# A change to a kernel

A Trainium2 kernel in Tile. Each change is traced through the code before it is run; then its result is given, and at the end why.

## The reference

~~~python
import numpy as np
import jax
import jax.numpy as jnp
def _softmax(x, axis=-1):
    return jax.nn.softmax(x, axis=axis)
def _gelu(x):
    return jax.nn.gelu(x, approximate=True)
def _silu(x):
    return jax.nn.silu(x)
def _sigmoid(x):
    return jax.nn.sigmoid(x)
def _layernorm(x, axis=-1, eps=1e-05):
    m = jnp.mean(x, axis=axis, keepdims=True)
    v = jnp.var(x, axis=axis, keepdims=True)
    return (x - m) / jnp.sqrt(v + eps)
def _scatter_add(tgt, idx, src, axis=0):
    return tgt.at[idx].add(src)
def _segment_sum(src, seg, n):
    return jax.ops.segment_sum(src, seg, n)
kernel_name = 'mk_adaln_d1_jaxref_r4_ba4b26'
def setup_inputs(seed: int=0):
    np.random.seed(seed)
    _w = jnp.asarray
    def _L0_attn_setup():
        import jax, jax.numpy as jnp
        import numpy as np
        NUM_HEADS = 16
        key = jax.random.key(seed)
        k1, k2, k3, k4 = jax.random.split(key, 4)
        B, N, D = (4, 512, 256)
        inputs = jax.random.normal(k1, (B, N, D), dtype=jnp.float32)
        w_in = jax.random.normal(k2, (3 * D, D), dtype=jnp.float32) * D ** (-0.5)
        w_out = jax.random.normal(k3, (D, D), dtype=jnp.float32) * D ** (-0.5)
        b_out = jax.random.normal(k4, (D,), dtype=jnp.float32) * 0.02
        return {'inputs': inputs, 'w_in': w_in, 'w_out': w_out, 'b_out': b_out}
    _L0_attn_in = _L0_attn_setup()
    def _L0_ffn_setup():
        import jax, jax.numpy as jnp
        import numpy as np
        DIM = 256
        def _reference_tuple_inner(x, W_r, W_k, W_v, mu_r, mu_k):
            B, T, C = x.shape
            x_prev = jnp.concatenate([jnp.zeros((B, 1, C), x.dtype), x[:, :-1, :]], axis=1)
            xr = mu_r * x + (1.0 - mu_r) * x_prev
            xk = mu_k * x + (1.0 - mu_k) * x_prev
            r = jax.nn.sigmoid(jnp.einsum('btc,dc->btd', xr, W_r))
            k = jnp.einsum('btc,dc->btd', xk, W_k)
            k_act = jnp.square(jax.nn.relu(k))
            out = r * jnp.einsum('btc,dc->btd', k_act, W_v)
            new_state = x[:, -1, :]
            return (out, new_state)
        key = jax.random.key(seed)
        ks = jax.random.split(key, 6)
        B, T, C = (8, 512, DIM)
        x = jax.random.normal(ks[0], (B, T, C), dtype=jnp.float32)
        s = 1.0 / np.sqrt(C)
        W_r = jax.random.uniform(ks[1], (C, C), jnp.float32, -s, s)
        W_k = jax.random.uniform(ks[2], (C, C), jnp.float32, -s, s)
        W_v = jax.random.uniform(ks[3], (C, C), jnp.float32, -s, s)
        mu_r = jax.random.uniform(ks[4], (C,), jnp.float32)
        mu_k = jax.random.uniform(ks[5], (C,), jnp.float32)
        return {'x': x, 'W_r': W_r, 'W_k': W_k, 'W_v': W_v, 'mu_r': mu_r, 'mu_k': mu_k}
    _L0_ffn_in = _L0_ffn_setup()
    _L0_c = _w((lambda *s: np.random.randn(*s).astype(np.float32) * 0.05)(8, 256))
    _L0_wmod = _w((lambda *s: np.random.randn(*s).astype(np.float32) * 0.05)(256, 6 * 256) * 256 ** (-0.5))
    _d = {'L0_attn_inputs': _L0_attn_in['inputs'], 'L0_attn_w_in': _L0_attn_in['w_in'], 'L0_attn_w_out': _L0_attn_in['w_out'], 'L0_attn_b_out': _L0_attn_in['b_out'], 'L0_ffn_W_r': _L0_ffn_in['W_r'], 'L0_ffn_W_k': _L0_ffn_in['W_k'], 'L0_ffn_W_v': _L0_ffn_in['W_v'], 'L0_ffn_mu_r': _L0_ffn_in['mu_r'], 'L0_ffn_mu_k': _L0_ffn_in['mu_k'], 'L0_c': _L0_c, 'L0_wmod': _L0_wmod}
    _x0 = _d['L0_attn_inputs']
    _d['L0_attn_inputs'] = jax.random.normal(jax.random.fold_in(jax.random.key(seed), 1), (8, 1024, 256), dtype=_x0.dtype)
    del _x0
    return _d
def reference(L0_attn_inputs, L0_attn_w_in, L0_attn_w_out, L0_attn_b_out, L0_ffn_W_r, L0_ffn_W_k, L0_ffn_W_v, L0_ffn_mu_r, L0_ffn_mu_k, L0_c, L0_wmod):
    def _L0_attn_ref(inputs, w_in, w_out, b_out):
        import jax, jax.numpy as jnp
        import numpy as np
        NUM_HEADS = 16
        B, N, D = inputs.shape
        H = NUM_HEADS
        Hd = D // H
        qkv = jnp.einsum('bnd,ed->bne', inputs, w_in)
        q, k, v = jnp.split(qkv, 3, axis=-1)
        q = q.reshape(B, N, H, Hd).transpose(0, 2, 1, 3)
        k = k.reshape(B, N, H, Hd).transpose(0, 2, 1, 3)
        v = v.reshape(B, N, H, Hd).transpose(0, 2, 1, 3)
        scores = jnp.einsum('bhqd,bhkd->bhqk', q, k) * Hd ** (-0.5)
        causal = jnp.triu(jnp.ones((N, N), dtype=bool), k=1)
        scores = jnp.where(causal, -jnp.inf, scores)
        attn = jax.nn.softmax(scores, axis=-1)
        out = jnp.einsum('bhqk,bhkd->bhqd', attn, v)
        out = out.transpose(0, 2, 1, 3).reshape(B, N, D)
        return jnp.einsum('bnd,ed->bne', out, w_out) + b_out
    def _L0_ffn_ref(x, W_r, W_k, W_v, mu_r, mu_k):
        import jax, jax.numpy as jnp
        import numpy as np
        DIM = 256
        def _reference_tuple_inner(x, W_r, W_k, W_v, mu_r, mu_k):
            B, T, C = x.shape
            x_prev = jnp.concatenate([jnp.zeros((B, 1, C), x.dtype), x[:, :-1, :]], axis=1)
            xr = mu_r * x + (1.0 - mu_r) * x_prev
            xk = mu_k * x + (1.0 - mu_k) * x_prev
            r = jax.nn.sigmoid(jnp.einsum('btc,dc->btd', xr, W_r))
            k = jnp.einsum('btc,dc->btd', xk, W_k)
            k_act = jnp.square(jax.nn.relu(k))
            out = r * jnp.einsum('btc,dc->btd', k_act, W_v)
            new_state = x[:, -1, :]
            return (out, new_state)
        return _reference_tuple_inner(x, W_r, W_k, W_v, mu_r, mu_k)[0]
    x = L0_attn_inputs
    mod = (_silu(L0_c) @ L0_wmod).reshape(L0_c.shape[0], 6, 1, -1)
    sa, ca, ga, sb, cb, gb = (mod[:, 0], mod[:, 1], mod[:, 2], mod[:, 3], mod[:, 4], mod[:, 5])
    ga = (2 * (ga >= 0) - 1) * jnp.maximum(jnp.abs(ga), 0.25)
    gb = (2 * (gb >= 0) - 1) * jnp.maximum(jnp.abs(gb), 0.25)
    h = _layernorm(x, axis=-1) * (1 + ca) + sa
    x = x + ga * _L0_attn_ref(h, L0_attn_w_in, L0_attn_w_out, L0_attn_b_out)
    h = _layernorm(x, axis=-1) * (1 + cb) + sb
    x = x + gb * _L0_ffn_ref(h, L0_ffn_W_r, L0_ffn_W_k, L0_ffn_W_v, L0_ffn_mu_r, L0_ffn_mu_k)
    return x
_drawn_inputs = setup_inputs
def setup_inputs(seed=0):
    import zlib
    import numpy as np
    out = dict(_drawn_inputs(seed))
    spreads = {}
    factors = {'L0_attn_b_out': 25.454,
     'L0_ffn_W_r': 8.0,
     'L0_ffn_W_k': 3.02,
     'L0_ffn_W_v': 2.769,
     'L0_ffn_mu_r': 8.0,
     'L0_ffn_mu_k': 5.006}
    for name, (base, spread) in spreads.items():
        noise = np.random.default_rng([zlib.crc32(name.encode()), seed]).standard_normal(out[name].shape)
        drawn = base * np.exp(spread * noise) if base else spread * noise
        out[name] = jnp.asarray(drawn.astype(out[name].dtype))
    for name, factor in factors.items():
        out[name] = (out[name] * factor).astype(out[name].dtype)
    return out
~~~

## The kernel

This version passes the check below. Parts that the changes do not touch are left out, as marked.

~~~python
from contextlib import ExitStack
import concourse.bass as bass
import concourse.tile as tile
from concourse import mybir
from concourse.masks import make_identity
from concourse._compat import with_exitstack
F32 = mybir.dt.float32
AF = mybir.ActivationFunctionType
ALU = mybir.AluOpType
AX = mybir.AxisListType
PSUM = bass.MemoryType.PSUM
P = 128
B, N, D = 8, 1024, 256
H, HD = 16, 16
DC = D // P
CW = 512
NC = N // CW
NT = CW // P
HG = 4
NG = H // HG
ST = 32
SP = 8
EPS = 1e-5
SCALE = HD**-0.5
MASKED = -1e30
VW = H * (HD + 1) + ST - HD - 1
KEPT = 4
STEPS = {
    "a": [(0, 0, True)],
    "b": [(0, 3, True), (0, 1, True)],
    "c": [(0, 2, True), (1, 2, True)],
    "d": [(1, 3, True), (1, 1, True)],
    "e": [(1, 0, True)],
    **{i: [(1, i, False)] for i in range(NT)},
    "f": [(0, 1, True)],
    "g": [(0, 2, True), (0, 3, True)],
    "h": [(1, 1, True)],
    "i": [(1, 2, True), (1, 3, True)],
}
WHOLE = tuple(range(NT))
ORDER = ("a", "b", "c", "d", "e", *WHOLE)
ORDER_S = ("a", 0, "b", "e", "c", "d", 1, 2, 3)
FIRST, LAST = ("a", "f", "g"), ("e", "h", "i")
LAG = 9
PIECES = {0: NT, 1: 2 * NT}
GROUPS = {
    "c": (0, ("a", "b", "c"), True),
    "e": (1, ("c", "d", "e"), False),
    1: (1, (0, 1), False),
    3: (1, (2, 3), True),
}
GROUPS_APART = {
    "g": (0, FIRST, True),
    1: (1, (0, 1), False),
    3: (1, (2, 3), False),
    "i": (1, LAST, True),
}
@with_exitstack
def adaln_block(
    ctx: ExitStack,
    tc: tile.TileContext,
    x: bass.AP,
    wqk: bass.AP,
    wv: bass.AP,
    wo: bass.AP,
    b_out: bass.AP,
    w_r: bass.AP,
    w_k: bass.AP,
    w_v: bass.AP,
    mu_r: bass.AP,
    mu_k: bass.AP,
    cT: bass.AP,
    wmod: bass.AP,
    out: bass.AP,
):
    nc = tc.nc
    const = ctx.enter_context(tc.tile_pool(name="const", bufs=1))
    sb = ctx.enter_context(tc.tile_pool(name="sb", bufs=1))
    dram = ctx.enter_context(tc.tile_pool(name="dram", bufs=1, space=bass.MemoryType.DRAM))
    ps_t = ctx.enter_context(tc.tile_pool(name="ps_t", bufs=4, space=PSUM))
    ps_s = ctx.enter_context(tc.tile_pool(name="ps_s", bufs=2, space=PSUM))
    def bank(name):
        return ps_t.tile([P, CW], F32, tag="t", name=name)
    late = [False]
    def bank_apart(name):
        if late[0]:
            return ps_s.tile([P, 2, CW], F32, tag="s", name=name)[:, 0, :]
        return bank(name)
    issued = {}
    strict = [False]
    start = [False]
    class InOrder:
        def __init__(self, engine, always=False):
            self.engine, self.always = engine, always
        def __getattr__(self, name):
            f = getattr(self.engine, name)
            def g(*args, **kwargs):
                made = f(*args, **kwargs)
                if self.always or strict[0] or start[0]:
                    before = issued.get(id(self))
                    if before:
                        tc.add_manual_dep(
                            made.ins,
                            before.name,
                            mybir.DependencyInfo(
                                mybir.DependencyClass.NoSync, mybir.DependencyReason.DATA
                            ),
                            reason="in order",
                        )
                    issued[id(self)] = made.ins
                return made
            return g
    pe, dve, act = InOrder(nc.tensor, True), InOrder(nc.vector), InOrder(nc.scalar)
    pool, sync = InOrder(nc.gpsimd), InOrder(nc.sync)
    clock = [-1]
    due = []
    def later(f, steps=1, urgent=False):
        if strict[0]:
            due.append((clock[0] + steps, not urgent, f))
        else:
            f()
    def transfers():
        some = sorted((d for d in due if d[0] <= clock[0]), key=lambda d: d[1])
        due[:] = [d for d in due if d[0] > clock[0]]
        for _, _, f in some:
            f()
    A = {(b, c): {} for b in range(B) for c in range(NC)}
    G = [dict() for _ in range(B)]
    U = [dict() for _ in range(B * NG)]
    def tokens(ap, b, c):
        return ap[b, c * CW : (c + 1) * CW, :].rearrange("(t p) d -> p t d", p=P)
    def load_xa(b, c):
        place = dict(tag="xb", bufs=3) if (b, c) == (0, 1) else dict(tag="xa")
        A[b, c]["xa"] = sb.tile([P, NT, D], F32, name=f"xa{b}_{c}", **place)
        sync.dma_start(A[b, c]["xa"], tokens(x, b, c))
    load_xa(0, 0)
    def load(ap, cols, name):
        t = const.tile([P, DC, cols], F32, tag=name, name=name)
        sync.dma_start(t, ap.rearrange("(c p) e -> p c e", p=P))
        return t
    scT = load(cT, B, "scT")
    wm = []
    for n, k in enumerate((0, 1, 3, 4)):
        wm.append(sb.tile([P, DC, D], F32, tag="w", bufs=8, name=f"wm{n}"))
# ... lines 145 to 149 left out
    for c in range(DC):
        padded.append(
            sb.tile([P, 2 * H, ST], F32, tag="mix", bufs=2, name=f"padded{c}")
        )
    of_padded = wqk.rearrange("(c p) (h e) -> c p h e", p=P, e=ST)
    def load_padded(heads):
        for n in range(2):
            of = slice(n * H + heads.start, n * H + heads.stop)
            for c in range(DC):
                sync.dma_start(padded[c][:, of, :], of_padded[c, :, of, :])
# ... lines 160 to 166 left out
    wqk_sb = const.tile([P, DC, 2 * D], F32, tag="wqk_sb", name="wqk_sb")
    wv_sb = load(wv, D, "wv_sb")
    wgate = const.tile([P, DC, 2, D], F32, tag="wgate", name="wgate")
# ... lines 170 to 178 left out
    mus = const.tile([P, 2, DC], F32, tag="mus", name="mus")
    for n, mu in enumerate((mu_r, mu_k)):
        sync.dma_start(mus[:, n, :], mu.rearrange("(c p) -> p c", p=P))
    b_bc = const.tile([P, D], F32, tag="b_bc", name="b_bc")
    sync.dma_start(b_bc, b_out.partition_broadcast(P))
    ident = const.tile([P, P], F32, tag="ident", name="ident")
    make_identity(nc, ident)
    m_half = const.tile([P, NT], F32, tag="m_half", name="m_half")
    pool.memset(m_half, -0.5)
    q_of, k_of = [], []
    for u in range(KEPT):
        q_of.append(const.tile([P, N], F32, tag=f"q{u}", name=f"q{u}"))
        k_of.append(const.tile([P, N], F32, tag=f"k{u}", name=f"k{u}"))
    zero = const.tile([P, 1], F32, tag="zero", name="zero")
    one = const.tile([P, 1], F32, tag="one", name="one")
    pool.memset(zero, 0.0)
    pool.memset(one, 1.0)
    def clear_strips(u):
        act.copy(q_of[u], zero.to_broadcast([P, N]))
        act.copy(k_of[u], one.to_broadcast([P, N]))
    v_of = []
    for n in range(2 * NC):
        v_of.append(const.tile([P, NT, VW], F32, tag=f"v{n}", name=f"v{n}"))
    padded_of = [
        [
            [
                dram.tile([NC, 2 * HG, ST, CW], F32, tag=f"pad{m}{n}{half}", name=f"pad{m}{n}{half}")
# ... lines 206 to 211 left out
    def clear_dram(m, half):
        for n, of in enumerate((q_of[3], k_of[3])):
            for c in range(NC):
                sync.dma_start(padded_of[m][n][half][c, :, HD:, :], of[:, :CW])
    def clear_v(n):
        to = v_of[n].rearrange("p t e -> p (t e)")
        act.copy(to, one.to_broadcast([P, NT * VW]))
    def strips(t):
        return t.rearrange("(j s) n -> j s n", s=ST)
    def row_of(t):
        return strips(t)[:, HD, :]
    def v_tile(b, i):
        return v_of[(b * NC + i // NT) % (2 * NC)][:, i % NT]
    modT = const.tile([P, 4, DC, B], F32, tag="modT", name="modT")
    sg = const.tile([P, DC, B], F32, tag="sg", name="sg")
    def modulation(n0):
        pm = bank(f"pm{n0}")
        for n in (n0, n0 + 1):
            for f in range(DC):
                at = ((n - n0) * DC + f) * B
                for c in range(DC):
                    pe.matmul(
                        pm[:, at : at + B],
                        wm[n][:, c, f * P : (f + 1) * P],
                        scT[:, c, :],
                        start=(c == 0),
                        stop=(c == DC - 1),
                    )
        dve.tensor_copy(
            modT[:, n0 : n0 + 2].rearrange("p k f b -> p (k f b)"), pm[:, : 2 * DC * B]
        )
        dve.tensor_scalar_add(modT[:, n0 + 1], modT[:, n0 + 1], 1.0)
    SHIFT_A, SCALE_A, SHIFT_B, SCALE_B = range(4)
    gates_of = dram.tile([B, 2 * D], F32, tag="gates", name="gates")
    def gates():
# ... lines 247 to 255 left out
        both = sb.tile([B, 2, 2 * D], F32, tag="h", bufs=2, name="gates")
# ... lines 257 to 265 left out
    def rows_of_gates(b):
        G[b]["gates"] = sb.tile([P, 2 * D], F32, tag="gates", name=f"gates{b}")
        sync.dma_start(G[b]["gates"], gates_of[b, :].partition_broadcast(P))
    def fold(b, n):
        gate = G[b]["gates"]
        name, of = (("wo", wo_sb), ("wv", wfv_sb))[n]
        G[b][name] = sb.tile([P, DC, D], F32, tag=f"{name}b", bufs=2, name=f"{name}b{b}")
        for c in range(DC):
            pool.tensor_mul(G[b][name][:, c, :], of[:, c, :], gate[:, n * D : (n + 1) * D])
        if n == 0:
            G[b]["bias"] = sb.tile([P, D], F32, tag="biasb", bufs=2, name=f"biasb{b}")
            pool.tensor_mul(G[b]["bias"], b_bc, gate[:, :D])
    def statistics(xt, S, tag, half):
        if half == 0:
            S["st"] = sb.tile([P, NT, 6], F32, tag="st", bufs=2, name=f"st{tag}")
            S["mv"] = sb.tile([P, NT, 2], F32, tag="mv", bufs=2, name=f"mv{tag}")
            S["rs"] = sb.tile([P, NT], F32, tag="rs", bufs=2, name=f"rs{tag}")
            S["away"] = sb.tile([P, NT], F32, tag="away", bufs=2, name=f"away{tag}")
# ... lines 284 to 293 left out
    def normalise(xt, S, tag, half):
        if half == 0:
            S["h"] = sb.tile([P, NT, D], F32, tag="h", bufs=2, name=f"h{tag}")
# ... lines 297 to 315 left out
    def transposed(h, to, b, d, shift, scale, name):
        pt = bank(name)
        for t in range(NT):
            pe.transpose(
                pt[:, t * P : (t + 1) * P], h[:, t, d * P : (d + 1) * P], ident
            )
        by, at = modT[:, scale, d, b : b + 1], modT[:, shift, d, b : b + 1]
        if d and (shift == SHIFT_A or late[0]):
            dve.tensor_scalar(to, pt, by, at, ALU.mult, ALU.add)
        else:
            act.activation(to, pt, AF.Identity, bias=at, scale=by)
    def rows(to, lhs, rhs, ts):
        for n, t in enumerate(ts):
            for d in range(DC):
                pe.matmul(
                    to[:, n * D : (n + 1) * D],
                    lhs[:, d, t * P : (t + 1) * P],
                    rhs[:, d, :],
                    start=(d == 0),
                    stop=(d == DC - 1),
                )
    def prep(b, c):
        S = A[b, c]
        def stats(half):
            statistics(S["xa"], S, f"a{b}_{c}", half)
        def norm(half):
            normalise(S["xa"], S, f"a{b}_{c}", half)
            if half == 0:
                return
            nxt = b * NC + c + 1
            if 1 < nxt < B * NC:
                later(lambda: load_xa(nxt // NC, nxt % NC))
        def turn():
            S["hT"] = sb.tile([P, DC, CW], F32, tag="hT", bufs=2, name=f"hT{b}_{c}")
            for d in range(DC):
                name = f"pta{b}_{c}_{d}"
                transposed(S["h"], S["hT"][:, d, :], b, d, SHIFT_A, SCALE_A, name)
        def qk(n, half):
            pq = bank(f"pq{b}_{c}_{n}_{half}")
            at = n * D + half * P
            for d in range(DC):
                pe.matmul(
                    pq,
                    wqk_sb[:, d, at : at + P],
                    S["hT"][:, d, :],
                    start=(d == 0),
                    stop=(d == DC - 1),
                )
            w = sb.tile([P, CW], F32, tag="qk", bufs=3, name=f"qk{b}_{c}_{n}_{half}")
            if n == 0:
                act.mul(w, pq, SCALE)
            else:
                act.copy(w, pq)
            later(lambda: sync.dma_start(padded_of[b % 2][n][half][c, :, :HD, :], w))
        def v(t0):
            pv = bank(f"pv{b}_{c}_{t0}")
            rows(pv, S["hT"], wv_sb, (t0, t0 + 1))
            to = v_of[(b * NC + c) % (2 * NC)]
            act.copy(
                to[:, t0 : t0 + 2, : H * (HD + 1)].rearrange(
                    "p t (h e) -> p t h e", e=HD + 1
                )[:, :, :, :HD],
                pv.rearrange("p (t h e) -> p t h e", t=2, e=HD),
            )
        return dict(
            stats0=lambda: stats(0),
            stats1=lambda: stats(1),
            norm0=lambda: norm(0),
            norm1=lambda: norm(1),
            turn=turn,
            q0=lambda: qk(0, 0),
            k0=lambda: qk(1, 0),
            q1=lambda: qk(0, 1),
            k1=lambda: qk(1, 1),
            v0=lambda: v(0),
            v2=lambda: v(2),
        )
    def direct(c, n, g):
        pq = bank(f"pd{c}_{n}_{g}")
        for d in range(DC):
            pe.matmul(
                pq,
                padded[d][:, n * H + g * HG : n * H + (g + 1) * HG, :].rearrange("p h e -> p (h e)"),
                A[0, c]["hT"][:, d, :],
                start=(d == 0),
                stop=(d == DC - 1),
            )
        to = (q_of, k_of)[n][g][:, c * CW : (c + 1) * CW]
        if n == 0:
            act.mul(to, pq, SCALE)
        else:
            act.activation(to, pq, AF.Identity, bias=below)
    def to_chip(u):
        b, g = divmod(u, NG)
        for n, of in enumerate((q_of, k_of)):
            heads = slice(g % 2 * HG, (g % 2 + 1) * HG)
            sync.dma_start(
                of[u % KEPT].rearrange("p (c n) -> p c n", c=NC),
                padded_of[b % 2][n][g // 2][:, heads].rearrange("c h s n -> (h s) c n"),
            )
    def maxima(u, k, half):
        V = U[u]
        q, kk = q_of[u % KEPT], k_of[u % KEPT]
        js = (2 * half, 2 * half + 1)
        pp = ps_s.tile([P, 2, CW], F32, tag="s", name=f"pp{u}_{k}_{half}")
        parts, at = [], 0
        for c, i, diagonal in STEPS[k]:
            if ("max", c) not in V:
                V["max", c] = sb.tile(
                    [P, c + 1, HG * NT], F32, tag=f"max{c}", bufs=2, name=f"max{u}_{c}"
                )
            t = NT - 1 - i if diagonal else i
            n = (t + 1) * P if diagonal else CW
            parts.append((c, t, slice(at, at + n), diagonal))
            at += n
        def products(m):
            if m >= len(parts):
                return
            c, t, cols, diagonal = parts[m]
            q0 = c * CW + t * P
            k0 = c * CW if diagonal else 0
            for n2, j in enumerate(js):
                rs = slice(j * ST, (j + 1) * ST)
                pe.matmul(
                    pp[:, n2, cols],
                    q[rs, q0 : q0 + P],
                    kk[rs, k0 : k0 + cols.stop - cols.start],
                    start=True,
                    stop=True,
                )
        def largest():
            for c, t, cols, diagonal in parts:
                n = cols.stop - cols.start
                mx = V["max", c][:, 0 if diagonal else 1]
                to = mx.rearrange("p (j t) -> p j t", t=NT)[:, js[0] : js[0] + 2, t]
                if diagonal:
                    for n2 in range(2):
                        dve.tensor_tensor_reduce(
# ... lines 454 to 458 left out
                            op0=ALU.add,
                            op1=ALU.max,
                            accum_out=to[:, n2 : n2 + 1],
                        )
                else:
                    dve.tensor_reduce(to, pp[:, :, cols], AX.X, ALU.max)
        return products, largest
    def join(u, c):
        V = U[u]
        if c:
            mx = V["max", c]
            dve.tensor_max(mx[:, 0], mx[:, 0], mx[:, 1])
    def subtract(u, c):
        V = U[u]
        mx = V["max", c]
        pt = bank(f"pmx{u}_{c}")
        pe.transpose(pt[: HG * NT, :P], mx[:, 0], ident)
        row = sb.tile([HG * NT, P], F32, tag="mrow", name=f"mrow{u}_{c}")
        act.mul(row, pt[: HG * NT, :P], -1.0)
        to = row_of(q_of[u % KEPT])[:, c * CW : (c + 1) * CW]
        later(
            lambda: sync.dma_start(
                to.rearrange("j (t n) -> j t n", t=NT),
                row,
            ),
            urgent=True,
        )
    def parts_of(k):
        parts, at = [], 0
        for c, i, diagonal in STEPS[k]:
            lo = i * P if diagonal else 0
            parts.append((c, c * NT + i if diagonal else i, lo, slice(at, at + CW - lo)))
            at += CW - lo
        return parts, at
    def weights(u, k, half):
        diagonal = STEPS[k][0][2]
        V = U[u]
        q, kk = q_of[u % KEPT], k_of[u % KEPT]
        js = (2 * half, 2 * half + 1)
        pw = [ps_t.tile([P, CW], F32, tag="t", name=f"pw{u}_{k}_{j}") for j in js]
        parts, total = parts_of(k)
        def products(m):
            if m >= len(parts):
                return
            c, kt, lo, cols = parts[m]
            for n2, j in enumerate(js):
                rs = slice(j * ST, (j + 1) * ST)
                pe.matmul(
                    pw[n2][:, cols],
                    kk[rs, kt * P : (kt + 1) * P],
                    q[rs, c * CW + lo : (c + 1) * CW],
                    start=True,
                    stop=True,
                )
        def exponentials():
            w = sb.tile([P, 2, CW], F32, tag="w", bufs=8, name=f"w{u}_{k}_{half}")
            for n2 in range(2):
                act.activation(w[:, n2, :total], pw[n2][:, :total], AF.Exp)
            if diagonal:
                blocks = len(parts)
                apart = parts[-1][3].start or CW
                on = w.rearrange("p h (m q) -> p h m q", q=apart)[:, :, :blocks, :P]
                pool.affine_select(
                    out=on,
                    in_=on,
                    pattern=[[0, 2], [0, blocks], [1, P]],
                    compare_op=ALU.is_ge,
                    fill=0.0,
                    base=0,
                    channel_multiplier=-1,
                )
            V["w", k, half] = w
        return products, exponentials
    def groups_of(u):
        return GROUPS_APART if u >= B * NG - 2 else GROUPS
    def attend(u, k, then):
        c, steps, _ = groups_of(u)[k]
        V = U[u]
        b, g = divmod(u, NG)
        po = bank(f"po{u}_{k}")
        parts = sorted(
            ((at, *part[1:]) for at in steps for part in parts_of(at)[0] if part[0] == c),
            key=lambda part: part[2],
        )
        ws = {(at, half): V["w", at, half] for at in steps for half in range(2)}
        for m, (at, kt, lo, cols) in enumerate(parts):
            for j in range(HG):
                pe.matmul(
                    po[j * ST : (j + 1) * ST, lo:],
                    v_tile(b, kt)[:, (g * HG + j) * (HD + 1) :][:, :ST],
                    ws[at, j // 2][:, j % 2, cols],
                    start=m == 0,
                    stop=m == len(parts) - 1,
                )
        then()
        if ("o", c) not in V:
            V["o", c] = sb.tile([P, CW], F32, tag="o", bufs=3, name=f"o{u}_{c}")
            act.copy(V["o", c], po)
        elif strict[0]:
            more = sb.tile([P, CW], F32, tag="more", bufs=2, name=f"more{u}_{k}")
            act.copy(more, po)
            pool.tensor_add(V["o", c], V["o", c], more)
        else:
            dve.tensor_add(V["o", c], V["o", c], po)
    def gather(u, c):
        V = U[u]
        b, g = divmod(u, NG)
        S = A[b, c]
        if g == 0:
            S["oT"] = sb.tile([P, DC, CW], F32, tag=f"oT{c}", bufs=2, name=f"oT{b}_{c}")
        if g % 2 == 0:
            S["od"] = dram.tile([2 * HG, ST, CW], F32, tag="od", bufs=4, name=f"od{u}_{c}")
        od = S["od"][(g % 2) * HG : (g % 2 + 1) * HG]
        sync.dma_start(od.rearrange("h s n -> (h s) n"), V["o", c])
        at = (g % 2) * HG * HD
        later(
            lambda: sync.dma_start(S["oT"][at : at + HG * HD, g // 2, :], od[:, :HD, :])
        )
    def turn_sums(u, c):
        o = U[u]["o", c]
        pt = bank(f"psum{u}_{c}")
        for t in range(NT):
            pe.transpose(pt[:, t * P : (t + 1) * P], o[:, t * P : (t + 1) * P], ident)
        inv = sb.tile([P, NT, HG], F32, tag="few", bufs=2, name=f"inv{u}_{c}")
        dve.reciprocal(inv, pt.rearrange("p (t j s) -> p t j s", t=NT, s=ST)[:, :, :, HD])
        wide = sb.tile([P, NT, HG, ST], F32, tag="over", bufs=2, name=f"wide{u}_{c}")
        dve.tensor_copy(wide, inv.unsqueeze(3).to_broadcast([P, NT, HG, ST]))
        U[u]["wide", c] = wide
    def gather_last(u, c):
        o, wide = U[u]["o", c], U[u]["wide", c]
        b, g = divmod(u, NG)
        po = bank(f"pinv{u}_{c}")
        for t in range(NT):
            pe.matmul(
                po[:, t * P : (t + 1) * P],
                wide[:, t].rearrange("p j s -> p (j s)"),
                ident,
                start=True,
                stop=True,
            )
        dve.tensor_mul(o, o, po)
        def side_by_side():
            for j in range(HG):
                at = (g % 2) * HG * HD + j * HD
                queue = act if j % 2 and c and u == B * NG - 1 else sync
                queue.dma_start(
                    A[b, c]["oT"][at : at + HD, g // 2, :], o[j * ST : j * ST + HD, :]
                )
        if c:
# ... lines 608 to 610 left out
    def spread_sums(b, c, d):
        S = A[b, c]
        S["few", d] = sb.tile([2 * HG * SP, CW // SP], F32, tag="few", bufs=2, name=f"few{b}_{c}_{d}")
        sync.dma_start(S["few", d], S["od"][:, HD, :].rearrange("h (s q) -> h s q", s=SP))
    def invert(b, c, d):
        few = A[b, c]["few", d]
        dve.reciprocal(few, few)
    def write_over(b, c, d):
        S = A[b, c]
        over = dram.tile([2 * HG, CW], F32, tag="over", bufs=4, name=f"over{b}_{c}_{d}")
        sync.dma_start(over.rearrange("h (s q) -> (h s) q", s=SP), S["few", d])
        S["overs", d] = over
    def read_over(b, c, d):
        S = A[b, c]
        S["over", d] = sb.tile([P, CW], F32, tag="over", bufs=2, name=f"ov{b}_{c}_{d}")
        sync.dma_start(
            S["over", d],
            S["overs", d].unsqueeze(1).to_broadcast([2 * HG, HD, CW]),
        )
    def divide(b, c, d):
        S = A[b, c]
        pool.tensor_mul(S["oT"][:, d, :], S["oT"][:, d, :], S["over", d])
    def post(b, c):
        S = A[b, c]
        before = {}
        def load_xb():
            S["x"] = sb.tile([P, NT, D], F32, tag="xb", bufs=3, name=f"xb{b}_{c}")
            sync.dma_start(S["x"], tokens(x, b, c))
        def bias():
            for t in range(NT):
                pool.tensor_add(S["x"][:, t, :], S["x"][:, t, :], G[b]["bias"])
        def flat(t0):
            return S["x"][:, t0 : t0 + 2, :].rearrange("p t e -> p (t e)")
        def project(t0):
            py = bank_apart(f"py{b}_{c}_{t0}")
            rows(py, S["oT"], G[b]["wo"], (t0, t0 + 1))
            dve.tensor_add(flat(t0), flat(t0), py)
        def stats(half):
            statistics(S["x"], S, f"b{b}_{c}", half)
        def norm(half):
            normalise(S["x"], S, f"b{b}_{c}", half)
        def turn():
            S["h2T"] = sb.tile([P, DC, CW + 1], F32, tag="h2T", name=f"h2T{b}_{c}")
            if c == 0:
                pool.memset(S["h2T"][:, :, 0:1], 0.0)
            else:
                pool.tensor_copy(S["h2T"][:, :, 0:1], A[b, 0]["edge"])
            for d in range(DC):
                to = S["h2T"][:, d, 1:]
                transposed(S["h"], to, b, d, SHIFT_B, SCALE_B, f"ptb{b}_{c}_{d}")
        def mix():
            if c == 0:
                S["edge"] = sb.tile([P, DC, 1], F32, tag="edge", name=f"edge{b}")
                pool.tensor_copy(S["edge"], S["h2T"][:, :, CW:])
            S["step"] = sb.tile([P, DC, CW], F32, tag="step", name=f"step{b}_{c}")
            S["mix"] = sb.tile([P, DC, CW], F32, tag="mix", bufs=2, name=f"mix{b}_{c}")
            for d in range(DC):
                pool.tensor_sub(
                    S["step"][:, d, :], S["h2T"][:, d, 1:], S["h2T"][:, d, :CW]
                )
        def mixed(n, d):
            dve.scalar_tensor_tensor(
                (S["mix"], S["step"])[n][:, d, :],
                S["step"][:, d, :],
                mus[:, n, d : d + 1],
                S["h2T"][:, d, :CW],
                ALU.mult,
                ALU.add,
            )
        def receptance(t0):
            pr = bank_apart(f"pr{b}_{c}_{t0}")
            rows(pr, S["mix"], wr_sb, (t0, t0 + 1))
            name = f"r{b}_{c}_{t0}"
            if (b, c) == (B - 1, NC - 1):
                r = sb.tile([P, 2, CW], F32, tag="w", bufs=8, name=name)[:, 0, :]
            else:
                r = sb.tile([P, CW], F32, tag="r", bufs=2, name=name)
            act.activation(r, pr, AF.Tanh, scale=0.5)
            S["r", t0] = r
        def key(e):
# ... lines 691 to 699 left out
            if e == 0:
                S["ka"] = sb.tile([P, DC, CW], F32, tag="mix", bufs=2, name=f"ka{b}_{c}")
# ... lines 702 to 704 left out
        def multiplied(t0):
            S["pv", t0] = pv = bank_apart(f"pkv{b}_{c}_{t0}")
            rows(pv, S["ka"], G[b]["wv"], (t0, t0 + 1))
        def valued(t0):
            r, pv = S["r", t0], S["pv", t0]
            dve.scalar_tensor_tensor(r, r, 1.0, pv, ALU.add, ALU.mult)
            pool.tensor_add(flat(t0), flat(t0), r)
            if t0:
                later(lambda: sync.dma_start(tokens(out, b, c), S["x"]))
        def tail(other):
            def columns(half):
                return slice(half * CW // 2, (half + 1) * CW // 2)
            st = sb.tile([P, NT, 6], F32, tag="st", bufs=2, name="st_last")
            mv = sb.tile([P, NT, 2], F32, tag="mv", bufs=2, name="mv_last")
            rs = sb.tile([P, NT], F32, tag="rs", bufs=2, name="rs_last")
            away = sb.tile([P, 2], F32, tag="away", bufs=2, name="away_last")
            h = sb.tile([P, NT, D], F32, tag="h", bufs=2, name="h_last")
            h2T = sb.tile([P, DC, CW + 1], F32, tag="h2T", name="h2T_last")
            step = sb.tile([P, DC, CW], F32, tag="step", name="step_last")
            S["mix"] = sb.tile([P, DC, CW], F32, tag="mix", bufs=2, name="mix_last")
# ... lines 725 to 773 left out
                def one(n, d):
                    dve.scalar_tensor_tensor(
                        (S["mix"], step)[n][:, d, of],
                        step[:, d, of],
                        mus[:, n, d : d + 1],
                        h2T[:, d, of],
                        ALU.mult,
                        ALU.add,
                    )
# ... lines 783 to 805 left out
            def values(half):
                t0 = 2 * half
                r = S["r", t0]
                for ts in ((t0,), (t0 + 1,)) if half else ((t0, t0 + 1),):
# ... lines 810 to 818 left out
                    )
            start[0] = True
            project(0)
            normal(0)
# ... lines 823 to 827 left out
            turned(1)
            late[0] = False
            mixed_half(0)
            mixed_half(1)
            S["ka"] = sb.tile([P, DC, CW], F32, tag="mix", bufs=2, name="ka_last")
# ... lines 833 to 838 left out
            values(1)
        return dict(
            load=load_xb,
            bias=bias,
            project0=lambda: project(0),
            project2=lambda: project(2),
            stats0=lambda: stats(0),
            stats1=lambda: stats(1),
            norm0=lambda: norm(0),
            norm1=lambda: norm(1),
            turn=turn,
            mix=mix,
            mixed00=lambda: mixed(0, 0),
            mixed01=lambda: mixed(0, 1),
            mixed10=lambda: mixed(1, 0),
            mixed11=lambda: mixed(1, 1),
            receptance0=lambda: receptance(0),
            receptance2=lambda: receptance(2),
            key0=lambda: key(0),
            key1=lambda: key(1),
            multiplied0=lambda: multiplied(0),
            multiplied2=lambda: multiplied(2),
            valued0=lambda: valued(0),
            valued2=lambda: valued(2),
            value0=lambda: (multiplied(0), valued(0)),
            value2=lambda: (multiplied(2), valued(2)),
            tail=tail,
        )
    soon = []
    turns = []
    def heat():
        pt = bank_apart(f"heat{clock[0]}")
        for n in range(5):
            pe.transpose(pt[:, :P], ident, ident)
    def step(T, T1, S, now, fill):
        alone = not (T and S)
        if not S and not late[0]:
            late[0] = True
        clock[0] = now
        transfers()
        parts = []
        for half in range(2):
            if T:
                parts.append((half, weights(*T, half)))
            if S:
                parts.append((half, maxima(*S, half if alone else 1 - half)))
        for half in range(1 if alone else 2):
            some = [p for at, p in parts if alone or at == half]
            for m in range(2):
                for products, _ in some:
                    products(m)
            for _, after in some:
                after()
        while soon and soon[0][0] <= now:
            soon.pop(0)[1]()
        for f in fill:
            f()
        if not S and not fill:
            heat()
        def turned_maxima():
            while turns and turns[0][0] <= now:
                turns.pop(0)[1]()
        if T1 and T1[1] in groups_of(T1[0]):
            finish(T1, now, turned_maxima)
        turned_maxima()
        if S:
            u = S[0]
            for c, _, _ in STEPS[S[1]]:
                left[u, c] = left.get((u, c), PIECES[c]) - 1
                if left[u, c] == 0:
                    join(u, c)
                    turns.append((now + 1, lambda c=c: subtract(u, c)))
        soon.sort(key=lambda z: z[0])
    def finish(T, now, then=lambda: None):
        u, k = T
        attend(u, k, then)
        c, _, ends = groups_of(u)[k]
        if ends:
            b, g = divmod(u, NG)
            if u >= B * NG - 2:
                soon.append((now + 1, lambda: turn_sums(u, c)))
                soon.append((now + 2, lambda: gather_last(u, c)))
                return
            soon.append((now + 1, lambda: gather(u, c)))
            if g % 2:
                for n, f in enumerate((spread_sums, invert, write_over, read_over)):
                    soon.append((now + 2 + n, lambda f=f: f(b, c, g // 2)))
                soon.append((now + 7, lambda: divide(b, c, g // 2)))
    left = {}
    n_fill = NG * len(ORDER)
    y, z = B * NG - 2, B * NG - 1
    units = [(u, k) for u in range(y) for k in ORDER]
    units_s = [(u, k) for u in range(y) for k in (ORDER_S if u else ORDER)]
    order_s = [
        *units_s,
        *[(y, k) for k in (*FIRST, *WHOLE)],
        *[(z, k) for k in FIRST],
        *[(y, k) for k in LAST],
        *[(z, k) for k in (*LAST, *WHOLE)],
    ]
    order_t = [
        *units,
        *[(y, k) for k in FIRST],
        *[(z, k) for k in FIRST],
        *[(y, k) for k in (*WHOLE, *LAST)],
        *[(z, k) for k in (*WHOLE, *LAST)],
    ]
    slots, early = ([[] for _ in range(len(order_t) + LAG)] for _ in range(2))
    POST = """
    -12 x.load; -6 x.bias; 6 x.project0; 7 x.stats0; 7 y.load; 8 x.project2; 9 x.stats1; 9 x.norm0;
    10 x.norm1; 10 y.bias; 11 x.turn; 12 x.mix; 13 x.mixed00; 13 x.mixed01; 15 y.project0;
    15 x.mixed10; 16 y.stats0; 17 y.norm0; 17 y.project2; 17 x.mixed11; 18 y.stats1;
    19 x.receptance0; 19 y.norm1; 20 y.turn; 20 x.receptance2; 20 x.key0; 21 y.mix; 22 x.key1;
    22 y.mixed00; 24 x.value0; 24 y.mixed01; 25 y.mixed10; 26 y.mixed11; 26 x.value2;
    28 y.receptance0; 29 y.receptance2; 29 y.key0; 31 y.key1; 33 y.value0; 35 y.value2
    """
    POST_LAST = """
    -12 x.load; -6 x.bias; 2 x.project0; 5 x.project2; 6 x.stats0; 7 y.load; 7 x.stats1; 8 y.bias;
    8 x.norm0; 9 x.norm1; 9 y.project0; 10 x.turn; 11 x.mix; 11 y.project2; 12 x.mixed00;
    12 y.stats0; 13 x.mixed01; 13 x.mixed10; 14 x.mixed11; 14 x.receptance0; 15 x.receptance2;
    15 y.stats1; 16 y.norm0; 17 x.key0; 17 y.norm1; 18 x.key1; 18 y.turn; 19 y.mix; 20 x.value0;
    20 y.mixed00; 21 y.mixed01; 21 y.mixed10; 22 x.value2; 22 y.mixed11; 22 y.receptance0;
    23 y.receptance2; 26 y.key0; 30 y.key1; 31 y.value0; 33 y.value2
    """
    PREP = """
    -9 m.stats0; -8 m.stats1; -6 m.norm0; -4 m.norm1; -3 m.turn; -2 n.stats0; 0 n.stats1; 1 m.q0;
    2 n.norm0; 2 m.k0; 2 m.v0; 4 n.norm1; 4 m.v2; 4 m.q1; 6 n.turn; 10 m.k1; 11 n.q0; 11 n.k0;
    13 n.q1; 13 n.k1; 22 n.v0; 31 n.v2
    """
    GATES = "16 rows; 26 fold0; 34 fold1"
    START = """
    0 n.turn; 3 m.q1; 4 m.k1; 5 n.q1; 6 n.k1; 7 m.v0; 8 m.v2; 11 n.v0; 13 n.v2
    """
    PREP_FIRST = """
    6 m.stats0; 7 m.stats1; 8 m.norm0; 9 m.norm1; 10 m.turn; 11 m.q0; 11 n.stats0; 11 m.k0;
    12 n.stats1; 13 n.norm0; 14 n.norm1; 15 n.turn; 16 n.q0; 17 n.k0; 19 m.v0; 20 m.v2; 20 m.q1;
    22 m.k1; 22 n.q1; 25 n.k1; 29 n.v0; 31 n.v2
    """
    END = """
    16 x.load; 18 x.bias; 26 y.load; 28 x.project0; 28 y.bias; 29 x.stats0; 29 x.project2;
    30 x.stats1; 30 x.norm0; 31 x.norm1; 31 x.turn; 32 x.mix; 32 x.mixed00; 33 x.mixed01;
    33 x.mixed10; 33 x.mixed11; 34 heat; 35 x.receptance0
    """
    def place(table, at, **of):
        for item in table.split(";"):
            n, name = item.split()
            whose, _, what = name.rpartition(".")
            f = of[whose][what] if whose else of[what]
            (early if what.startswith("norm") else slots)[at + int(n)].append(f)
    first, second = prep(0, 0), prep(0, 1)
    place(START, 0, m=first, n=second)
    for n, of in (
        (0, (0, 0, 1)),
        (1, (1, 0, 0)),
        (1, (1, 1, 0)),
        (2, (0, 1, 1)),
        (2, (1, 0, 1)),
        (3, (1, 1, 1)),
    ):
        slots[n].append(lambda of=of: direct(*of))
    slots[2].append(lambda: compact())
    for n, m, half in ((1, 0, 1), (4, 1, 0), (6, 1, 1), (8, 0, 0)):
        slots[n].append(lambda m=m, half=half: clear_dram(m, half))
    slots[17].append(gates)
    slots[9].append(lambda: modulation(2))
    slots[6].append(lambda: clear_v(2))
    slots[7].append(lambda: clear_v(3))
    for u in range(2, B * NG):
        n = max((u - 3) * len(ORDER) + LAG + 1, LAG + u)
        if u >= NG and u % NG == 0:
            n += len(ORDER)
        slots[n].append(lambda u=u: to_chip(u))
    ready = {}
    for b in range(B):
        at = LAG + b * n_fill
        ready[b] = post(b, 0), post(b, 1)
        if b:
            place(POST if b < B - 1 else POST_LAST, at, x=ready[b - 1][0], y=ready[b - 1][1])
        if b < B - 1:
            place(PREP if b else PREP_FIRST, at, m=prep(b + 1, 0), n=prep(b + 1, 1))
        place(
            GATES,
            at if b < B - 1 else at - LAG,
            rows=lambda b=b: rows_of_gates(b),
            fold0=lambda b=b: fold(b, 0),
            fold1=lambda b=b: fold(b, 1),
        )
    place(END, at, x=ready[b][0], y=ready[b][1], heat=heat)
    mask = const.tile([P, CW], F32, tag="mask", name="mask")
    pool.memset(mask, 0.0)
    pool.affine_select(
        out=mask,
        in_=mask,
        pattern=[[-1, CW]],
        compare_op=ALU.is_ge,
        fill=MASKED,
        base=CW - P,
        channel_multiplier=1,
    )
    below = const.tile([P, 1], F32, tag="below", name="below")
    def warm(count, name):
        pt = bank(name)
        for n in range(count):
            pe.matmul(pt[:, :P], ident, ident, start=True, stop=True)
    def compact():
        for c in range(DC):
            act.copy(
                wqk_sb[:, c, :].rearrange("p (h e) -> p h e", e=HD), padded[c][:, :, :HD]
            )
    start[0] = True
    dve.tensor_reduce(
        below, ident.rearrange("p (j m s) -> p j m s", m=2, s=HD)[:, :, 1, :], AX.XY, ALU.add
    )
    clear_strips(3)
    warm(18, "warm0")
    act.activation(sg, scT, AF.Tanh, scale=0.5)
    dve.tensor_scalar(sg, sg, 1.0, 0.5, ALU.add, ALU.mult)
    dve.tensor_mul(scT, scT, sg)
    for n in range(2):
        clear_v(n)
    first["stats0"](), first["stats1"]()
    first["norm0"](), first["norm1"]()
    modulation(0)
    first["turn"]()
    direct(0, 0, 0), direct(0, 1, 0)
    for f in ("stats0", "stats1", "norm0", "norm1"):
        second[f]()
    start[0] = False
    strict[0] = True
    for now, f in enumerate(e + f for e, f in zip(early, slots)):
        step(
            order_t[now - LAG] if now >= LAG else None,
            order_t[now - LAG - 1] if now > LAG else None,
            order_s[now] if now < len(order_s) else None,
            now,
            f,
        )
    strict[0] = False
    finish(order_t[-1], len(slots))
    for n, f in ((1, "receptance2"), (2, "key0"), (2, "key1")):
        soon.append((len(slots) + n, ready[B - 1][0][f]))
    soon.sort(key=lambda z: z[0])
    strict[0] = True
    while soon or due:
        clock[0] += 1
        transfers()
        while soon and soon[0][0] <= clock[0]:
            soon.pop(0)[1]()
    strict[0] = False
    ready[B - 1][1]["tail"](ready[B - 1][0])
def kernel(
    L0_attn_inputs,
# ... lines 1091 to 1100 left out
):
# ... lines 1102 to 1120 left out
    }
    nc = bacc.Bacc("TRN2", target_bir_lowering=False, num_devices=1)
    arrays, args = {}, []
    for name, a in given.items():
        a = np.ascontiguousarray(a)
        arrays[f"in_{name}"] = a
        args.append(
            nc.dram_tensor(
# ... lines 1129 to 1131 left out
    args.append(nc.dram_tensor("out_0", (B, N, D), F32, kind="ExternalOutput").ap())
    with tile.TileContext(nc) as tc:
        adaln_block(tc, *args)
    r = run_bass_kernel_spmd(nc, [arrays], core_ids=[0])
    return r.results[0]["out_0"]
~~~

## The check

Each version is built for the chip and then run in the instruction-level simulator with its race detector on. The run must end, and the outputs must be finite and agree with the reference within bounds. A version can fail by a data race, a semaphore race, a deadlock, NaN or inf, wrong values, a read of memory that it has not written, or a refusal by the build. The simulator fills memory that was never written with NaN and refuses most reads of bytes that still belong to an earlier tile. Tile gives a tile its slot at its first write; tiles of one tag take their slots in the order in which the code first writes them, while other ready work may be reordered; a deadlock over slots is found when the kernel is built.

## Change 1, to the kernel above

~~~diff
--- before.py
+++ after.py
@@ -55,6 +55,7 @@
     3: (1, (2, 3), False),
     "i": (1, LAST, True),
 }
+GROUPS_LAST = {**GROUPS_APART, "i": (1, LAST, False), 3: (1, (2, 3), True)}
 @with_exitstack
 def adaln_block(
     ctx: ExitStack,
@@ -530,7 +531,7 @@
             V["w", k, half] = w
         return products, exponentials
     def groups_of(u):
-        return GROUPS_APART if u >= B * NG - 2 else GROUPS
+        return {y: GROUPS_APART, z: GROUPS_LAST}.get(u, GROUPS)
     def attend(u, k, then):
         c, steps, _ = groups_of(u)[k]
         V = U[u]
@@ -941,7 +942,7 @@
         *[(y, k) for k in FIRST],
         *[(z, k) for k in FIRST],
         *[(y, k) for k in (*WHOLE, *LAST)],
-        *[(z, k) for k in (*WHOLE, *LAST)],
+        *[(z, k) for k in (*LAST, *WHOLE)],
     ]
     slots, early = ([[] for _ in range(len(order_t) + LAG)] for _ in range(2))
     POST = """
@@ -952,13 +953,17 @@
     22 y.mixed00; 24 x.value0; 24 y.mixed01; 25 y.mixed10; 26 y.mixed11; 26 x.value2;
     28 y.receptance0; 29 y.receptance2; 29 y.key0; 31 y.key1; 33 y.value0; 35 y.value2
     """
+    POST_INTO_LAST = POST.replace(
+        "29 y.key0; 31 y.key1; 33 y.value0; 35 y.value2",
+        "31 y.key0; 37 y.key1; 40 y.value0; 42 y.value2",
+    )
     POST_LAST = """
     -12 x.load; -6 x.bias; 2 x.project0; 5 x.project2; 6 x.stats0; 7 y.load; 7 x.stats1; 8 y.bias;
     8 x.norm0; 9 x.norm1; 9 y.project0; 10 x.turn; 11 x.mix; 11 y.project2; 12 x.mixed00;
     12 y.stats0; 13 x.mixed01; 13 x.mixed10; 14 x.mixed11; 14 x.receptance0; 15 x.receptance2;
     15 y.stats1; 16 y.norm0; 17 x.key0; 17 y.norm1; 18 x.key1; 18 y.turn; 19 y.mix; 20 x.value0;
-    20 y.mixed00; 21 y.mixed01; 21 y.mixed10; 22 x.value2; 22 y.mixed11; 22 y.receptance0;
-    23 y.receptance2; 26 y.key0; 30 y.key1; 31 y.value0; 33 y.value2
+    21 y.mixed00; 21 y.mixed01; 22 x.value2; 22 y.mixed10; 23 y.mixed11; 24 y.receptance0;
+    25 y.receptance2; 26 y.key0; 30 y.key1; 31 y.value0; 33 y.value2
     """
     PREP = """
     -9 m.stats0; -8 m.stats1; -6 m.norm0; -4 m.norm1; -3 m.turn; -2 n.stats0; 0 n.stats1; 1 m.q0;
@@ -967,12 +972,12 @@
     """
     GATES = "16 rows; 26 fold0; 34 fold1"
     START = """
-    0 n.turn; 3 m.q1; 4 m.k1; 5 n.q1; 6 n.k1; 7 m.v0; 8 m.v2; 11 n.v0; 13 n.v2
+    0 n.turn; 3 m.q1; 4 m.k1; 5 n.q1; 6 heat; 7 n.k1; 8 heat; 10 m.v0; 11 m.v2; 13 n.v0; 13 n.v2
     """
     PREP_FIRST = """
-    6 m.stats0; 7 m.stats1; 8 m.norm0; 9 m.norm1; 10 m.turn; 11 m.q0; 11 n.stats0; 11 m.k0;
-    12 n.stats1; 13 n.norm0; 14 n.norm1; 15 n.turn; 16 n.q0; 17 n.k0; 19 m.v0; 20 m.v2; 20 m.q1;
-    22 m.k1; 22 n.q1; 25 n.k1; 29 n.v0; 31 n.v2
+    5 m.stats0; 6 m.stats1; 7 m.norm0; 8 m.norm1; 9 m.turn; 10 m.q0; 11 m.k0; 11 n.stats0;
+    12 n.stats1; 13 n.norm0; 14 n.norm1; 15 n.turn; 16 n.q0; 17 n.k0; 19 m.v0; 20 m.q1; 22 m.k1;
+    24 n.q1; 26 n.k1; 28 m.v2; 29 n.v0; 31 n.v2
     """
     END = """
     16 x.load; 18 x.bias; 26 y.load; 28 x.project0; 28 y.bias; 29 x.stats0; 29 x.project2;
@@ -986,7 +991,7 @@
             f = of[whose][what] if whose else of[what]
             (early if what.startswith("norm") else slots)[at + int(n)].append(f)
     first, second = prep(0, 0), prep(0, 1)
-    place(START, 0, m=first, n=second)
+    place(START, 0, m=first, n=second, heat=heat)
     for n, of in (
         (0, (0, 0, 1)),
         (1, (1, 0, 0)),
@@ -997,10 +1002,10 @@
     ):
         slots[n].append(lambda of=of: direct(*of))
     slots[2].append(lambda: compact())
-    for n, m, half in ((1, 0, 1), (4, 1, 0), (6, 1, 1), (8, 0, 0)):
+    for n, m, half in ((1, 0, 1), (13, 1, 0), (16, 1, 1), (20, 0, 0)):
         slots[n].append(lambda m=m, half=half: clear_dram(m, half))
     slots[17].append(gates)
-    slots[9].append(lambda: modulation(2))
+    slots[10].append(lambda: modulation(2))
     slots[6].append(lambda: clear_v(2))
     slots[7].append(lambda: clear_v(3))
     for u in range(2, B * NG):
@@ -1013,7 +1018,7 @@
         at = LAG + b * n_fill
         ready[b] = post(b, 0), post(b, 1)
         if b:
-            place(POST if b < B - 1 else POST_LAST, at, x=ready[b - 1][0], y=ready[b - 1][1])
+            place({B - 1: POST_LAST, B - 2: POST_INTO_LAST}.get(b, POST), at, x=ready[b - 1][0], y=ready[b - 1][1])
         if b < B - 1:
             place(PREP if b else PREP_FIRST, at, m=prep(b + 1, 0), n=prep(b + 1, 1))
         place(
~~~

### Trace

1. Hunks in order.
- `GROUPS_LAST` and `groups_of`: unit z=31 gets `"i"` not ending and `3` ending; y=30 keeps `GROUPS_APART`.
- `order_t` for z becomes `LAST` then `WHOLE`: touches tags "w", "o", "more", PSUM "t".
- `POST_INTO_LAST` (b=6, at=225, working on batch 5): y.key0 31, key1 37, value0 40, value2 42. Tags "mix", "r", "xb", "wvb".
- `POST_LAST`: y.mixed00, y.mixed10, y.mixed11 and y.receptance move one or two slots later.
- `START`: two `heat`, n.k1 to 7, m.v0 10, m.v2 11, n.v0 and n.v2 13. Buffers `v_of[0]`, `v_of[1]`, `padded_of[0]`, tag "hT".
- `PREP_FIRST` (at=9): m chain one earlier, n.q1 24, n.k1 26, m.v2 28.
- `clear_dram` for (1,0), (1,1), (0,0) moves to slots 13, 16, 20; `modulation(2)` to 10.

2. Clock. `len(ORDER)`=9, `n_fill`=36, `LAG`=9. `order_t[i]` runs at now=i+9 and its `attend` at i+10, after the fill of that step. `later` work by default runs at the start of the next step. `to_chip(u)` slot: `max((u-3)*9+10, 9+u)`, plus 9 when u≥4 and u%4==0. So u=2→11, u=3→12, u=4→28, u=5→28, u=6→37, u=7→46, u=8→64.

3. Does `clear_dram` still precede each whole read of `padded_of`? `to_chip` reads all 32 rows per head, including rows `HD:`. `padded_of[0][.][1]` is cleared at 1 and read at 11. (1,0) is cleared at 13 and read at 28. (1,1) at 16, read at 37. (0,0) at 20, first read by u=8 at 64. Every clear is traced before its read, so Tile orders them.

4. What does `clear_dram` copy at the new slots? Its source is `for n, of in enumerate((q_of[3], k_of[3]))`, `of[:, :CW]`. `clear_strips(3)` fills these with zero and one. `to_chip(3)` writes `of[u % KEPT]` = `q_of[3]`, `k_of[3]` in full at slot 12. In the passing code the clears sat at 1, 4, 6, 8, all before 12. Now 13, 16 and 20 come after it. Tile tracks the read after that write, so the copies take unit 3's strips: partitions j*32+0..15 hold q or k of heads 12 to 15, partitions j*32+16..31 hold 0 or 1. At slot 20 the row `HD` also may hold maxima, since unit 3's maxima steps run at now 27 to 35; that is after 20, so it does not.

5. Where do these land? The destination `[c, :, HD:, :]` is 8 heads × 16 rows × 512 = 128 rows, matched in order with 128 source partitions. Head h row 16+s takes partition 16h+s. Even h take partitions 0–15, 32–47, 64–79, 96–111: real q or k data. Odd h take the 0 or 1 rows. So in `padded_of[1][n][0]`, `[1][n][1]` and `[0][n][0]` heads 0, 2, 4, 6 have padding rows filled with batch 0's q (scaled) and k of chunk 0.

6. Effect. `products` contract `rs = slice(j * ST, (j + 1) * ST)`, all 32 rows. For an even head the score gains the sum over rows 17–31 of q′·k′, which depends on both query and key, so softmax does not cancel it. Row 16 of q is overwritten by `subtract` with −max, and it multiplies k row 16, which should be one and now holds k′ of feature 0 for that key. The exponent becomes s + extra − max·k′(key). With x layer-normed and `w_in` scaled by D^-0.5, k′ is about unit normal, scores about unit normal, maxima near 3 to 5. The exponent stays within a few tens, far below the fp32 overflow of exp near 88, and the sums are positive. The weights are finite and wrong for half the heads of batches 1, 3, 5, 7 and a quarter of the heads in batches 2, 4, 6. The padding is never rewritten, since `qk` writes only `:HD`. The gate magnitude is at least 0.25, so the error reaches the output.

7. Could an earlier failure come first? START reads. n.k1 at 7 stores at 8, before `to_chip(2)` at 11. Unit 0's group "c" (index 2) attends at 12 and reads `v_tile(0, 0..3)`: m.v0 at 10, m.v2 at 11, both earlier. Group "e" (index 4) attends at 14 with tiles 4–7: n.v0, n.v2 at 13. Closed.

8. Tag "hT", bufs=2. hT0_0 and hT0_1 are live; hT1_0 is written at 9+9=18, after the last reader of hT0_0 (m.v2, 11). hT1_1 at 24 follows hT0_1's last reader at 13. m.v2 of batch 1 is at 37 and n.v2 at 40; batch 2's m.turn is 45−3=42, n.turn 51. Both find a released slot.

9. PREP_FIRST reads. m.q0 19, m.k0 20, n.q0 25, n.k0 26 precede `to_chip(4)` at 28. m.q1 29, m.k1 31, n.q1 33, n.k1 35 (stored at 36) precede `to_chip(6)` at 37. Unit 4's first attend is index 38, now 48, after m.v2 at 37. m.stats0 at 14 needs `xa` of (1,0), loaded after the prologue's `second["norm1"]` while `strict` is false, so at once. `modulation(2)` at 10 feeds x.turn at 56; `wm` holds "w" slots, with exponentials from now 9 taking two per step: six by step 11, those of "a" and "b" freed at 12, and `wm[2]`, `wm[3]` are read at 10, as the count of eight allows.

10. POST_INTO_LAST. The replaced string lies on one line of `POST`, so it matches. Batch 5's y.key0 is 256, key1 262, value0 265, value2 267. POST_LAST has at=261: x.mix at 272 needs "mix" and "step" slots, free after 267 and 262. x.load of batch 6 at 249 and y.load at 268: "xb" has three slots, xb5_1 is stored at 268. x.receptance0 at 275 follows valued2 at 267 on "r". `fold(6,1)` at 259 takes the second "wvb" slot beside wvb5. `key` is partly left out. No cycle shows.

11. Order of z. `order_s` indices: y FIRST 270–272, WHOLE 273–276, z FIRST 277–279, y LAST 280–282, z LAST 283–285, WHOLE 286–289. z's chunk 1 completes 8 pieces at 289, `subtract` at 290, its DMA at 291. `order_t`: z LAST is index 283, now 292, after 291. Group "i" creates `V["o",1]` with `start=m == 0` on the lo=0 part covering all columns; group 3 ends in the final `finish`. "w" peaks at six plus two. `heat` at 6 and 8 takes a "t" bank with `late` false, with no reader, as `warm` does through the same tag; Tile releases it after its writes.

12. Weighing. Steps 7 to 11 close. The moved `clear_dram` calls read `q_of[3]` and `k_of[3]` after `to_chip(3)` overwrote them, in an order Tile enforces on every schedule, with written and finite data. A deadlock from the reshuffled slots or an overflow in exp is possible but not shown. The forecast is finite wrong values.

Verdict before the run: it gives wrong values (chance of passing: 4 in 100).

### Result

The version produced NaN or inf.

~~~text
NonfiniteError: dt.float32@pw4_d_0_2241_set:[[512, 128], [1, 512]]_acted has 79 nonfinite elements, 0.12054443359375%
~~~

## Trying a fix

Steps 4 and 5 hold: `pw4_d_0` is unit 4, step "d", head 0, reading `padded_of[1][n][0]`, which `clear_dram` filled at slot 13 from the overwritten `q_of[3]`, `k_of[3]`. Its exponential overflows in 79 elements, beyond step 6's estimate. The three clears must precede `to_chip(3)` at 12.

~~~diff
--- before.py
+++ after.py
@@ -1003,5 +1003,5 @@
         slots[n].append(lambda of=of: direct(*of))
     slots[2].append(lambda: compact())
-    for n, m, half in ((1, 0, 1), (13, 1, 0), (16, 1, 1), (20, 0, 0)):
+    for n, m, half in ((1, 0, 1), (9, 1, 0), (10, 1, 1), (11, 0, 0)):
         slots[n].append(lambda m=m, half=half: clear_dram(m, half))
     slots[17].append(gates)
~~~

At slots 9, 10 and 11 the copies still read the zeros and ones of `clear_strips(3)`, and `to_chip(3)` at 12 waits for those reads. Each clear remains later than in the passing kernel and precedes the first whole read at 28, 37 or 64. No tile is added. The remaining risk is a slot deadlock or an order fault in the other moved items, some of which rest on left-out lines; the printed counts show none. Chance of passing: 88 in 100.

The patched version passed the check.

The run confirms that clears at slots 9, 10 and 11, before `to_chip(3)`, cure the fault; the patched version was not run on a chip. They stay later than the original 4, 6 and 8, and no wait beyond the original kind is added. Only the spread out to slot 20 is given up. The change's other hunks passed together, and none is proven alone. No second place needs mending.

## Why change 1 failed

The rule comes from the code: −max in q row `HD` bounds the exponent only against a k row of ones. Here it is score − max·k′, which negative k′ leaves unbounded. Before the change, slots 4, 6 and 8 kept the constants intact, because all three copies were traced ahead of the overwrite. A chip would be harmed, because program order itself copies the wrong data.

The trace in hindsight. Steps 4 and 5 hold. Step 6 went wrong: "The exponent stays within a few tens, far below the fp32 overflow of exp near 88". It assumed unit-normal k′ and scores, which treats q′ and k′ as independent, and "maxima near 3 to 5", which ignored its own extra term.

The same step had written "s + extra − max·k′(key)". That form has no upper bound near zero, and it grows with a product of two data values over every corrupted head of seven batches. One overflow anywhere is met before outputs are compared.

The printed setup also draws x from `fold_in(jax.random.key(seed), 1)` and `w_in` from a split of the same key, so independence needed checking. If the two draws coincide, which was not run, batch 0's token e is 16 times row e of `w_in`. Both chunks hold the same copy, so in head 0 of a corrupted half q′≈4 at columns 192–207 of chunk 1, whose queries see all of chunk 0, meets k′≈16 at columns 448–463 of chunk 0, and a maximum near 64 overflows against k′ below about −1.4.

Step 12 called overflow "possible but not shown" and ranked it below wrong values. The run of the patched version showed no second fault.

To carry over. When a step that copies constants out of a reused buffer is rescheduled, check that it still precedes the buffer's first overwrite. If the corrupted constant carries the max subtraction ahead of an exp, the exponent has lost its bound, so rank inf above finite wrong values unless a bound is shown for the actual inputs.
